# A change to a kernel

A Trainium2 kernel in raw Bass. Each change is traced through the code before it is run; then its result is given, and at the end why.

## The inputs

From the reference program:

~~~python
kernel_name = 'mk_flamingo_gated_d4_seqx_r8_942a25'
~~~

The reference program's inputs, by name, type and shape:

~~~text
x: float32 [32, 128, 128]
ctx_1024: float32 [32, 128, 128]
mask_BxSxS2_if1: int32 [32, 128, 128]
mask_1x1xSxS2_bf1: bool [1, 1, 128, 128]
g_xattn: float32 [4]
g_ffn: float32 [4]
L0_xattn_w_q: float32 [128, 128]
L0_xattn_w_k: float32 [128, 128]
L0_xattn_w_v: float32 [128, 128]
L0_xattn_w_o: float32 [128, 128]
L0_xattn_b_o: float32 [128]
L0_ffn_gate_w: float32 [8, 128]
L0_ffn_gate_bias: float32 [8]
L0_ffn_w1: float32 [8, 128, 128]
L0_ffn_w3: float32 [8, 128, 128]
L0_ffn_w2: float32 [8, 128, 128]
L0_ffn_sw1: float32 [256, 128]
L0_ffn_sw3: float32 [256, 128]
L0_ffn_sw2: float32 [128, 256]
L1_xattn_Wq: float32 [128, 128]
L1_xattn_bq: float32 [128]
L1_xattn_Wk: float32 [128, 128]
L1_xattn_bk: float32 [128]
L1_xattn_Wv: float32 [128, 128]
L1_xattn_bv: float32 [128]
L1_xattn_Wo: float32 [128, 128]
L1_xattn_bo: float32 [128]
L1_ffn_Wq: float32 [16, 64, 128]
L1_ffn_Wk: float32 [16, 64, 128]
L1_ffn_Wv: float32 [8, 64, 128]
L1_ffn_Ws: float32 [16, 8, 128]
L1_ffn_Wd: float32 [16, 8, 128]
L1_ffn_Wo: float32 [8, 128, 64]
L2_xattn_ig_kernel: float32 [384, 4]
L2_xattn_ig_bias: float32 [4]
L2_xattn_fg_kernel: float32 [384, 4]
L2_xattn_fg_bias: float32 [4]
L2_xattn_outnorm_weight: float32 [4, 32]
L2_ffn_w1: float32 [512, 128]
L2_ffn_conv_w: float32 [512, 1, 3]
L2_ffn_conv_b: float32 [512]
L2_ffn_w2: float32 [128, 512]
L3_xattn_Wq: float32 [128, 128]
L3_xattn_bq: float32 [128]
L3_xattn_Wk: float32 [128, 128]
L3_xattn_bk: float32 [128]
L3_xattn_Wv: float32 [128, 128]
L3_xattn_bv: float32 [128]
L3_xattn_Wo: float32 [128, 128]
L3_xattn_bo: float32 [128]
L3_xattn_W1: float32 [128, 512]
L3_xattn_b1: float32 [512]
L3_xattn_W2: float32 [512, 128]
L3_xattn_b2: float32 [128]
L3_xattn_ln1_g: float32 [128]
L3_xattn_ln1_b: float32 [128]
L3_xattn_ln2_g: float32 [128]
L3_xattn_ln2_b: float32 [128]
L3_ffn_gate_w: float32 [16, 128]
L3_ffn_bias_e: float32 [16]
L3_ffn_up_w: float32 [16, 64, 128]
L3_ffn_down_w: float32 [16, 128, 64]
L3_ffn_shared_up: float32 [256, 128]
L3_ffn_shared_down: float32 [128, 256]
~~~

## The kernel

This version passes the check below. Parts that the changes do not touch are left out, as marked.

~~~python
from contextlib import ExitStack
import numpy as np
import concourse.bass as bass
from concourse import mybir
F32 = mybir.dt.float32
BF16 = mybir.dt.bfloat16
I32 = mybir.dt.int32
U8 = mybir.dt.uint8
ALU = mybir.AluOpType
ACT = mybir.ActivationFunctionType
AX = mybir.AxisListType
B, S, D = 32, 128, 128
G = 2
LANES = 2
TURNS = B // (G * LANES)
T = G * S
H, DH = 16, 8
HQ = 4
NEG = -1.0e30
LN_EPS = 1e-5
E0, F0 = 8, 2
E1, D1 = 8, 64
NH2, DH2 = 4, 32
F2 = 512
# ... lines 25 to 36 left out
def weave(*lanes):
    heads = [[next(g), n, g] for n, g in enumerate(lanes)]
    while heads:
        head = min(heads, key=lambda h: (h[0], h[1]))
        beat = next(head[2], None)
# ... lines 42 to 50 left out
    def n(self, i, j=0):
        return i * self.per + j + 1
class Ticks:
# ... lines 54 to 57 left out
    def up(self, k):
        self.n[k] += 1
# ... lines 60 to 66 stand in the diff
        wq1=128, bq1=1, wk1=128, bk1=1, wv1=128, wo1=128,
        sq1=H * D1, sk1=H * D1, sv1=E1 * D1, sg1=2 * H * E1, so1=E1 * D1 // 128 * 128,
        gk2=3 * 2 * NH2, gb2=2 * NH2, nw2=128, cw1=F2, conv=3 * F2, cw2=F2,
# ... lines 70 to 73 left out
    at, cols = 0, {}
    for name, n in sizes.items():
        cols[name] = (at, n)
        at += n
    return cols, at
COLS, NCOLS = weight_columns()
BIAS_ROWS = dict(bo0=(0, 0), bv1=(0, 128), bo1=(0, 256), bv3=(0, 384), bo3=(32, 0), fb2_3=(32, 128), convb=(64, 0))
def b3(ap, n=G):
    return ap.rearrange("p (b c) -> p b c", b=n)
def bc(ap, axis, n):
    a = ap.unsqueeze(axis)
    shape = list(a.shape)
    shape[axis] = n
    return a.broadcast_to(shape)
def cols(n, width=128):
    return slice(n * width, (n + 1) * width)
def build(nc, x_in, ctx_in, ctxT_in, mask0_in, mask1_in, w_in, pick_in, out):
    with ExitStack() as ctx:
        def sb(name, cols, dt=F32, parts=128):
            return ctx.enter_context(nc.sbuf_tensor(name, [parts, cols], dt))
        def pair(name, cols, dt=F32):
            return [sb(f"{name}_{k}", cols, dt) for k in range(LANES)]
        def sem(name):
            return ctx.enter_context(nc.semaphore(name))
        def signal(name, per):
            return Signal([sem(f"{name}_{k}") for k in range(LANES)], per)
        s_w1, s_w2 = sem("w1_loaded"), sem("w2_loaded")
        s_setup, s_gates, s_rows = sem("setup"), sem("gates"), sem("rows")
        s_wsum, s_wtot, s_quant = sem("wsum"), sem("wtot"), sem("quant")
        ctx_ld, x_ld, out_st = signal("ctx_ld", 48), signal("x_ld", 16), signal("out_st", 16)
        x_up = signal("x_up", 8)
# ... lines 105 to 114 stand in the diff
        ac_ps, th_ok, h_ok = signal("ac_ps", 20), signal("th_ok", 10), signal("h_ok", 20)
        gp_ok, gT_ps, gT_ok = signal("gp_ok", 2), signal("gT_ps", 2), signal("gT_ok", 2)
        wd_ps, hw_ok = signal("wd_ps", 16), signal("hw_ok", 16)
        g1_ps, g1_ok, t1_ok = signal("g1_ps", 1), signal("g1_ok", 1), signal("t1_ok", 1)
        tile_ps, tile_ok = signal("tile_ps", 22), signal("tile_ok", 22)
        mv_ok, rc_ok, oa_ok, m4_ok = signal("mv_ok", 4), signal("rc_ok", 8), signal("oa_ok", 8), signal("m4_ok", 8)
        u_ok, uT_ps, uT_ok = signal("u_ok", 2), signal("uT_ps", 2), signal("uT_ok", 2)
        g2_ps, sp_ok, lf_ok, cu_ps = (signal(n, 1) for n in ("g2_ps", "sp_ok", "lf_ok", "cu_ps"))
        dg_ok, a_ps, an_ok, d_ok = (signal(n, 4) for n in ("dg_ok", "a_ps", "an_ok", "d_ok"))
        c_ps, c_ok, cT_ps, cT_ok = (signal(n, 4) for n in ("c_ps", "c_ok", "cT_ps", "cT_ok"))
# ... lines 125 to 131 stand in the diff
            return wt[:, start + a:start + (n if b is None else b)]
        m1_ld = sb("m1_ld", 128, U8)
        identb, ones, causb = sb("identb", 128, BF16), sb("ones", 128), sb("causb", 128, BF16)
        mb1 = sb("mb1", 128, BF16)
        onesb, rowsb = sb("onesb", 128, BF16), sb("rowsb", 512, BF16, 67)
        tg = sb("tg", 8)
        half = sb("half", 8)
        bq1s = sb("bq1s", 2)
        wstat = sb("wstat", 8)
        wconv = w("conv")
        w2b = w("cw1", 0, F2 // 2).bitcast(BF16)
        ident = w("ident")
        pick0b = sb("pick0b", E0, BF16)
        pick3b = sb("pick3b", E3 // 2 * 128, BF16, 3 * E3)
        qk = pair("qk", 2 * 8 * T)
# ... lines 147 to 149 left out
        m_ld, mb0 = pair("m_ld", T, I32), pair("mb0", T, BF16)
        x, ctxN, ctxT, xn, xnT = (pair(n, T) for n in ("x", "ctxN", "ctxT", "xn", "xnT"))
        va, oa = pair("va", G * H * (D1 + 1)), pair("oa", G * H * D1)
        pv1 = pair("pv1", G * E1 * D1)
        U = pair("U", E1 * D1)
        gs, gm, gt = (pair(n, G * 256) for n in ("gs", "gm", "gt"))
        prod = pair("prod", 2 * 1024)
        P, PT = pair("P", 2 * 512), pair("PT", 2 * 512)
        nm = pair("nm", 16)
# ... lines 159 to 165 stand in the diff
        gw1, gw2 = [o[:, 0:512] for o in oa], [o[:, 512:1024] for o in oa]
        r2 = [v[:, 0:G * F2 // 2].bitcast(BF16) for v in va]
# ... lines 168 to 174 stand in the diff
            return pe.matmul(acc, onesb[row:row + 3, :], rowsb[row:row + 3, col:col + n], start=False, stop=True)
        def pe_turn(pe, k, i, j, src, n):
# ... lines 177 to 180 left out
        def pe_small_attention(pe, k, i, s):
# ... lines 182 to 189 left out
            pe.matmul(bank(k, 0)[:, 0:T], wk, ctxT[k][:, :], start=True, stop=True).then_inc(k_ps[k], 1)
# ... lines 191 to 195 left out
            e.then_inc(v_ps[k], 1)
            yield t0 + 0.1 * span
            pe_turn(pe, k, i, (XN_A0, XN_A1)[s], xn[k], 2)
# ... lines 199 to 246 stand in the diff
                e = pe.transpose(bank(k, 0)[:, cols(b)], oa[k][:, cols(b)], ident)
            e.then_inc(oT_ps[k], 1)
            yield t0 + 0.95 * span
            pe.wait_ge(oT_ok[k], oT_ok.n(i, s))
            for b in range(G):
                o = bank(k, 1)[:, cols(b)]
# ... lines 253 to 258 stand in the diff
            pe_turn(pe, k, i, XN_M0, xn[k], 0)
            yield t0 + 0.1 * span
# ... lines 261 to 264 left out
            for n in range(E0 + F0):
# ... lines 266 to 270 left out
                first = 2 if n % 2 == 0 else 0
# ... lines 272 to 303 left out
        def pe_switched_attention(pe, k, i):
            t0, span = begins(k, i, SW), SPAN[SW]
            qA, kA = qk[k][:, 0:8 * T], qk[k][:, 8 * T:16 * T]
            v4 = va[k][:, :].rearrange("p (b h d) -> p b h d", b=G, h=H)
# ... lines 308 to 318 left out
            for n in range(16):
# ... lines 320 to 322 left out
                if n in (2, 3):
                    pe.wait_ge(tile_ok[k], tile_ok.n(i, 0 + n - 2))
                if n >= 4:
# ... lines 326 to 365 stand in the diff
                if b == 1:
                    pe.wait_ge(uT_ok[k], uT_ok.n(i, 0))
                for n in range(4):
                    e = pe.transpose(bank(k, 0)[:, cols(n)], U[k][:, cols(n)], ident)
# ... lines 370 to 377 left out
        def pe_mlstm(pe, k, i):
            t0, span = begins(k, i, ML), SPAN[ML]
            NGK = 2 * NH2
            v4 = va[k][:, 0:G * NH2 * (DH2 + 1)].rearrange("p (b h d) -> p b h d", b=G, h=NH2)
# ... lines 382 to 395 left out
            for s in range(6):
                slot = t0 + (0.3 + 0.09 * s) * span
# ... lines 398 to 549 left out
            pe_sum_tiles(pe, k, i, 1, "down3", hw_ok.n(i, 15))
        def pe_quantise(pe):
# ... lines 552 to 558 stand in the diff
                yield from pe_mixture0(pe, k, i)
                yield from pe_small_attention(pe, k, i, 1)
# ... lines 561 to 563 left out
                yield from pe_wide_attention(pe, k, i)
                yield from pe_mixture3(pe, k, i)
# ... lines 566 to 578 stand in the diff
            if u >= 2:
                act.wait_ge(o_ps[k], o_ps.n(i, n - 2))
            act.activation(PT[k][:, 512 * (u % 2):512 * (u % 2) + maps * 128], bank(k, 2)[:, 0:maps * 128],
                           ACT.Copy).then_inc(pT_ok[k], 1)
        def act_small_attention(act, k, i, s):
            stage = (A0, A1)[s]
# ... lines 585 to 605 stand in the diff
        def act_mixture0(act, k, i):
            t0, span = begins(k, i, M0), SPAN[M0]
            sc = gs[k][:, 0:G * E0]
            yield t0 + 0.08 * span
            act_turned(act, k, i, XN_M0, 0)
            for n in range(E0 + F0):
                if n == 1:
                    yield t0 + 0.13 * span
                    act.wait_ge(lg_ok[k], lg_ok.n(i))
                    act.activation(sc, sc, ACT.Exp).then_inc(sg_ok[k], 1)
                yield t0 + (0.12 + 0.055 * n) * span
                act.wait_ge(ac_ps[k], ac_ps.n(i, n))
                act.activation(th[k][n % 4][:, 0:T], bank(k, 2 if n % 2 == 0 else 0)[:, 0:T], ACT.Tanh,
                               scale=0.5).then_inc(th_ok[k], 1)
            yield t0 + 0.72 * span
            act_gates_turned(act, k, i, 0, 3 * E0)
        def act_gates_turned(act, k, i, s, rows):
            act.wait_ge(gT_ps[k], gT_ps.n(i, s))
            act.activation(gateT[k][0:rows, :], bank(k, 2)[:, 0:T // 2].bitcast(BF16)[0:rows, :], ACT.Copy).then_inc(gT_ok[k], 1)
        def act_switched_attention(act, k, i):
            t0, span = begins(k, i, SW), SPAN[SW]
            qA, kA = qk[k][:, 0:8 * T], qk[k][:, 8 * T:16 * T]
# ... lines 628 to 631 left out
            act.activation(gs[k][:, :], bank(k, 1)[:, :], ACT.Copy).then_inc(g1_ok[k], 1)
            for b in range(G):
                act.wait_ge(tile_ps[k], tile_ps.n(i, 0 + b))
                act.activation(pv1[k][:, cols(b, 512)], bank(k, 2 + b)[:, :], ACT.Copy, scale=0.5).then_inc(tile_ok[k], 1)
            act.wait_ge(g1_ok[k], g1_ok.n(i))
            act.activation(gt[k][:, :], gs[k][:, :], ACT.Tanh, scale=0.5).then_inc(t1_ok[k], 1)
            for n in range(16):
                yield t0 + (0.075 + 0.007 * n) * span
# ... lines 640 to 660 stand in the diff
                act.activation(pv1[k][:, cols(b, 512)], bank(k, 0)[:, :], ACT.Copy).then_inc(uT_ok[k], 1)
        def act_mlstm(act, k, i):
# ... lines 663 to 666 left out
            v4 = va[k][:, 0:G * NH2 * (DH2 + 1)].rearrange("p (b h d) -> p b h d", b=G, h=NH2)
# ... lines 668 to 673 left out
            act.activation(ab, ab, ACT.Exp, scale=-1.0).then_inc(at.up(k), 1)
# ... lines 675 to 678 left out
            for s in range(6):
                slot = t0 + (0.32 + 0.09 * s) * span
                if 1 <= s < 5:
# ... lines 682 to 686 left out
                    for b in range(G):
                        e = act.activation(P[k][:, 512 * (h % 2) + 128 * b:][:, 0:128], bank(k, h % 2)[:, cols(b)], ACT.Exp,
                                           bias=nm[k][:, 2 * h + b:2 * h + b + 1])
# ... lines 690 to 697 left out
        def act_conv_ffn(act, k, i):
# ... lines 699 to 702 left out
            for s in range(3):
                if s < 2:
                    yield t0 + (0.3 + 0.2 * s) * span
                    act.wait_ge(hb_ps[k], hb_ps.n(i, s))
                    act.activation(th[k][s], bank(k, 1 + s)[:, :], ACT.Tanh, scale=0.5).then_inc(hb_th[k], 1)
                if s >= 1:
# ... lines 709 to 711 left out
                    act.activation(r2T[k][:, cols(b, F2)], bank(k, 3)[:, 0:256].bitcast(BF16), ACT.Copy).then_inc(rT_ok[k], 1)
        def act_wide_attention(act, k, i):
            t0, span = begins(k, i, WA), SPAN[WA]
            qA, kA = qk[k][:, 0:T], qk[k][:, 8 * T:9 * T]
            yield t0 + 0.02 * span
            act.wait_ge(k_ps[k], k_ps.n(i, 2))
            act.activation(kA, bank(k, 0)[:, 0:T], ACT.Identity, bias=w("bk3")).then_inc(k_ok[k], 1)
            yield t0 + 0.12 * span
            act_turned(act, k, i, XN_WA, 2)
            yield t0 + 0.16 * span
# ... lines 722 to 728 stand in the diff
            act.wait_ge(oT_ps[k], oT_ps.n(i, 2))
            act.activation(oT[k][:, :], bank(k, 1)[:, 0:T], ACT.Copy).then_inc(oT_ok[k], 1)
            yield t0 + 0.67 * span
            act_turned(act, k, i, XN_WA2, 2)
            for n in range(4):
                yield t0 + (0.71 + 0.01 * n) * span
                act.wait_ge(tile_ps[k], tile_ps.n(i, 18 + n))
                act.activation(qk[k][:, cols(2 + n, T)], bank(k, (1, 3, 0, 2)[n])[:, 0:T], ACT.Relu,
                               bias=w("fb1_3", n, n + 1)).then_inc(tile_ok[k], 1)
# ... lines 738 to 797 left out
        def dve_top(dve, k, src, width, reps, mask, work1, work2, rev):
# ... lines 799 to 802 left out
            for rep in range(reps):
# ... lines 804 to 807 left out
                dve.tensor_tensor(a3, c3, bc(r, 2, width), ALU.is_equal).then_inc(vt.up(k), 1)
                yield
                dve.wait_ge(vt[k], vt.n[k])
                dve.tensor_tensor(a3, a3, bc(rev, 1, n), ALU.mult).then_inc(vt.up(k), 1)
                dve.wait_ge(vt[k], vt.n[k])
                dve.tensor_reduce(r, a3, AX.X, ALU.max).then_inc(vt.up(k), 1)
                yield
                dve.wait_ge(vt[k], vt.n[k])
                dve.tensor_tensor(a3, a3, bc(r, 2, width), ALU.is_equal).then_inc(vt.up(k), 1)
# ... lines 817 to 820 left out
                if rep == 0:
                    dve.tensor_copy(mask, work1).then_inc(vt.up(k), 1)
# ... lines 823 to 832 stand in the diff
                e = dve.tensor_scalar(m, m, -NEG / 10, None, ALU.min)
            e.then_inc(nm_ok[k], 1)
        def dve_small_attention(dve, k, i, s):
# ... lines 836 to 839 left out
            if s == 0:
# ... lines 841 to 846 left out
                dve.tensor_scalar(mb0[k][:, :], m_ld[k][:, :], 0.0, NEG, ALU.is_equal, ALU.mult)
# ... lines 848 to 887 stand in the diff
                              ALU.mult).then_inc(o_ok[k], 1)
        def dve_mixture0(dve, k, i):
            t0, span = begins(k, i, M0), SPAN[M0]
            ne = G * E0
# ... lines 892 to 962 left out
        def dve_switched_attention(dve, k, i):
# ... lines 964 to 1006 left out
            def mix_values(b, h):
                sums = []
                for hh in (h, h + 2):
                    p = product(bc(mix[:, b, 0, hh:hh + 2, :], 2, D1), bc(pv4[:, b, :, :], 1, 2), "p (h d e) -> p h d e",
                                h=2, e=E1)
                    sums.append((len(made) - 1, v4[:, b, hh:hh + 2, 0:D1], p))
                for s in sums:
                    total(*s)
            def mix_outputs(b, ex):
                sums = []
                for x_ in (ex, ex + 1):
                    p = product(o4[:, b, :, :], bc(sel[:, b, 1, :, x_], 1, D1), "p (d h) -> p d h", h=H)
                    sums.append((len(made) - 1, u3[:, x_, :], p))
                for s in sums:
                    total(*s)
            for n in range(4):
                yield t0 + (0.14 + 0.05 * n) * span
# ... lines 1024 to 1054 stand in the diff
                if n == 0:
                    dve.wait_ge(oa_ok[k], oa_ok.n(i, 7))
                    dve.wait_ge(m4_ok[k], m4_ok.n(i, 7))
                    dve.wait_ge(uT_ps[k], uT_ps.n(i, 0))
                mix_outputs(1, 2 * n)
            dve.memset(sm[k][:, 31:32], 0.0).then_inc(u_ok[k], 1)
            yield t0 + 0.995 * span
            dve_gated_add(dve, k, i, SW, Y_SW, 1)
        def dve_mlstm(dve, k, i):
# ... lines 1064 to 1069 left out
            v4 = va[k][:, 0:G * NH2 * (DH2 + 1)].rearrange("p (b h d) -> p b h d", b=G, h=NH2)
# ... lines 1071 to 1214 left out
        def dve_wide_attention(dve, k, i):
# ... lines 1216 to 1225 left out
            dve.wait_ge(v_ps[k], v_ps.n(i, 2))
            dve.tensor_copy(v3[:, :, 0:D], b3(bank(k, 1)[:, 0:T])).then_inc(v_ok[k], 1)
            yield t0 + 0.15 * span
            dve.wait_ge(xn_ok[k], xn_ok.n(i, XN_WA))
# ... lines 1230 to 1236 stand in the diff
            dve.wait_ge(o_ps[k], o_ps.n(i, 24))
            dve.reciprocal(rec, o3[:, :, D]).then_inc(vt.up(k), 1)
            dve.wait_ge(vt[k], vt.n[k])
            dve.tensor_tensor(b3(oa[k][:, 0:T]), o3[:, :, 0:D], bc(rec, 2, D), ALU.mult).then_inc(o_ok[k], 1)
# ... lines 1241 to 1250 left out
            dve.tensor_tensor(n3, n3, bc(w("g1_3"), 1, G), ALU.mult).then_inc(vt.up(k), 1)
# ... lines 1252 to 1326 left out
        def dve_setup(dve):
# ... lines 1328 to 1334 left out
            dve.wait_ge(s_w1, 48)
            dve.tensor_copy(identb[:, :], ident)
# ... lines 1337 to 1342 stand in the diff
            for m in range(3):
                pick = w("part3", m, m + 1)[0:67, :]
# ... lines 1345 to 1355 left out
            dve.memset(wstat[:, 0:1], 0.0).then_inc(s_setup, 1)
            dve.wait_ge(s_setup, 1)
        def dve_quantise(dve):
            steps = Ticks([sem("quant_step")])
            yield 60.0
            dve.wait_ge(s_w2, 16)
            dve.tensor_scalar(bq1s[:, 1:2], w("bq3"), D ** -0.5, None, ALU.mult)
            for n, name in enumerate(("cw1", "cw2")):
                c = 4 * n
                yield 60.0 + 2 * n
# ... lines 1366 to 1372 stand in the diff
                dve.tensor_scalar(w(name), w(name), wstat[:, c + 2:c + 3], ROUND, ALU.mult, ALU.add).then_inc(steps.up(0), 1)
                dve.wait_ge(steps[0], steps.n[0])
                dve.tensor_scalar(w(name), w(name), ROUND, 1.0, ALU.subtract, ALU.min).then_inc(steps.up(0), 1)
                dve.wait_ge(steps[0], steps.n[0])
                dve.tensor_scalar(w(name), w(name), -1.0, None, ALU.max).then_inc(steps.up(0), 1)
                dve.wait_ge(steps[0], steps.n[0])
            yield 65.0
            dve.tensor_scalar(wstat[:, 7:8], wstat[:, 4:5], 0.5, tg[:, 6:7], ALU.mult, ALU.mult)
            for c in range(3):
                dve.scalar_tensor_tensor(wconv[:, cols(c, F2)], w("cw1"), wstat[:, 0:1], wconv[:, cols(c, F2)], ALU.mult,
                                         ALU.mult).then_inc(steps.up(0), 1)
            dve.wait_ge(steps[0], steps.n[0])
# ... lines 1385 to 1426 left out
        def _(sp):
# ... lines 1428 to 1435 left out
            first = COLS["sq1"][0]
# ... lines 1437 to 1444 left out
            for i in range(TURNS):
                for k in range(LANES):
# ... lines 1447 to 1453 left out
                    sp.dma_start(out[n:n + G, :, :].rearrange("b t c -> t b c"), b3(y_st[k])).then_inc(out_st[k], 16)
            for k in range(LANES):
                sp.wait_ge(out_st[k], 16 * TURNS)
def pack_weights(v):
# ... lines 1458 to 1465 left out
    p = np.arange(128)
    f = {k: np.asarray(a) for k, a in v.items()}
    parts = dict(
# ... lines 1469 to 1475 stand in the diff
        pick0=np.tile(np.eye(E0, dtype=np.float32), (128 // E0, 1)),
        gates=row(np.concatenate([f["g_xattn"], f["g_ffn"]])),
# ... lines 1478 to 1507 left out
    rows = dict(bo0=f["L0_xattn_b_o"], bv1=f["L1_xattn_bv"], bo1=f["L1_xattn_bo"], bv3=f["L3_xattn_bv"],
# ... lines 1509 to 1517 left out
    ctx = np.asarray(inputs["ctx_1024"])
# ... lines 1519 to 1533 left out
~~~

## The check

Each version is built for the chip and then run in the instruction-level simulator with its race detector on. The run must end, and the outputs must be finite and agree with the reference within bounds. A version can fail by a data race, a semaphore race, a deadlock, NaN or inf, wrong values, a read of memory that it has not written, or a refusal by the build. The simulator fills memory that was never written with NaN and refuses most reads of bytes that still belong to an earlier tile.

## Change 1, to the kernel above

~~~diff
--- before.py
+++ after.py
@@ -60,7 +60,7 @@
         return self.sems[k]
 def weight_columns():
     sizes = dict(
-        ident=128, causal=128, triu=128, head16=H, rev8=8, rev4=4, rev16=16, rows=512, part3=3, pick0=E0,
+        ident=128, causal=128, triu=128, head4=4, rev8=8, rev4=4, rev16=16, rows=512, part3=3, pick0=E0,
         gates=8,
         wq0=128, wk0=128, wv0=128, wo0=128,
         gw0=E0, gb0=E0, w1_0=(E0 + F0) * 128, w3_0=(E0 + F0) * 128, w2_0=(E0 + F0) * 128,
@@ -105,10 +105,11 @@
         ve, pw = signal("ve", 11), signal("pw", 11)
         xn_ok, xnT_ps, xnT_ok = signal("xn_ok", 9), signal("xnT_ps", 9), signal("xnT_ok", 9)
         y_ps = signal("y_ps", 8)
-        k_ps, k_ok, km_ok = signal("k_ps", 3), signal("k_ok", 3), signal("km_ok", 8)
+        k_ps, k_ok = signal("k_ps", 3), signal("k_ok", 3)
         v_ps, v_ok = signal("v_ps", 3), signal("v_ok", 3)
         q_ps, q_ok = signal("q_ps", 3), signal("q_ok", 3)
-        s_ps, nm_ok, p_ok = signal("s_ps", 25), signal("nm_ok", 25), signal("p_ok", 25)
+        s_ps, nm_ok, p_ok = signal("s_ps", 13), signal("nm_ok", 13), signal("p_ok", 25)
+        ov_ok, ot_ps = signal("ov_ok", 4), signal("ot_ps", 4)
         pT_ps, pT_ok, o_ps = signal("pT_ps", 25), signal("pT_ok", 25), signal("o_ps", 25)
         o_ok, oT_ps, oT_ok = signal("o_ok", 5), signal("oT_ps", 3), signal("oT_ok", 3)
         lg_ps, lg_ok, sg_ok = signal("lg_ps", 2), signal("lg_ok", 1), signal("sg_ok", 2)
@@ -125,7 +126,7 @@
         h_ps, en_ok, ee_ok, hn_ok = (signal(n, 4) for n in ("h_ps", "en_ok", "ee_ok", "hn_ok"))
         hb_ps, hb_th, r2_ok, rT_ps, rT_ok = (signal(n, 2) for n in ("hb_ps", "hb_th", "r2_ok", "rT_ps", "rT_ok"))
         vt, at, = Ticks([sem(f"dve_step_{k}") for k in range(LANES)]), Ticks([sem(f"act_step_{k}") for k in range(LANES)])
-        banks = [ctx.enter_context(nc.psum_tensor(f"bank{i}", [128, 512], F32)) for i in range(8)]
+        banks = [ctx.enter_context(nc.psum_tensor(f"banks{i}", [128, 1024], F32)) for i in range(4)]
         wt = sb("w_sb", NCOLS)
         def w(name, a=0, b=None):
             start, n = COLS[name]
@@ -159,7 +160,8 @@
         st, mv, rs = pair("st", 6 * G), pair("mv", 2 * G), pair("rs", 16)
         sm, tp = pair("sm", 32), pair("tp", 64)
         y_st = [w("cw2", k * T, (k + 1) * T) for k in range(LANES)]
-        kT = [p[:, 0:T] for p in prod]
+        bkm = sb("bkm", 4)
+        oTu = [o[:, 1024:1536] for o in oa]
         qT = [g[:, 0:T] for g in gs]
         oT = xnT
         th = [[p[:, cols(n, 512)] for n in range(4)] for p in prod]
@@ -168,7 +170,9 @@
         r2T = [v[:, G * F2 // 2:G * F2].bitcast(BF16) for v in va]
         xqT = [g[:, 0:G * 130].rearrange("p (b t) -> p b t", t=130) for g in gt]
         def bank(k, n):
-            return banks[4 * k + n]
+            return banks[2 * k + n // 2][:, cols(n % 2, 512)]
+        def bank_pair(k):
+            return banks[2 * k][:, :]
         def add_bias(pe, acc, name):
             row, col = BIAS_ROWS[name]
             n = acc.shape[1]
@@ -199,48 +203,61 @@
             yield t0 + 0.12 * span
             pe.wait_ge(xnT_ok[k], xnT_ok.n(i, (XN_A0, XN_A1)[s]))
             pe.matmul(bank(k, 3)[:, 0:T], wq, xnT[k][:, :], start=True, stop=True).then_inc(q_ps[k], 1)
-            km = qk[k][:, :].rearrange("p (b h t) -> p b h t", b=G, h=H)
-            v4 = va[k][:, 0:G * H * (DH + 1)].rearrange("p (b h d) -> p b h d", b=G, h=H)
-            O = bank(k, 3)
-            for u in range(10):
-                slot = t0 + (0.16 + 0.075 * u) * span
-                n = 8 * s + u
-                if u < 8:
+            km = qk[k][:, 0:G * 512].rearrange("p (b n) -> p b n", b=G)
+            v4 = va[k][:, 0:G * H * 32].rearrange("p (b h d) -> p b h d", b=G, h=H)
+            def scores(p):
+                b, first = p // 2, 2 * (p % 2)
+                if p == 0:
+                    pe.wait_ge(q_ok[k], q_ok.n(i, s))
+                    pe.wait_ge(k_ok[k], k_ok.n(i, s))
+                    pe.wait_ge(v_ok[k], v_ok.n(i, s))
+                else:
+                    pe.wait_ge(p_ok[k], p_ok.n(i, 8 * s + 2 * p - 1))
+                for c in range(2):
+                    rows = cols(first + c, 32)
+                    pe.matmul(bank(k, c), qT[k][rows, cols(b)], km[rows, b, :], start=True, stop=False, skip_group_check=True)
+                mask = mb0[k][:, cols(b)] if s == 0 else mb1[:, :]
+                for c in range(2):
+                    e = pe.matmul(bank(k, c), identb[:, :], bc(mask, 1, HQ), start=False, stop=True, skip_group_check=True)
+                e.then_inc(s_ps[k], 1)
+            def values(u):
+                b, g = divmod(u, 4)
+                pe.wait_ge(pT_ok[k], pT_ok.n(i, 8 * s + u))
+                if u == 4:
+                    pe.wait_ge(ov_ok[k], ov_ok.n(i, 2 * s))
+                for j in range(HQ):
+                    e = pe.matmul(bank(k, 3)[32 * j:32 * j + 32, cols(g)], v4[:, b, HQ * g + j, :],
+                                  PT[k][:, 512 * (u % 2) + 128 * j:][:, 0:128], start=True, stop=True,
+                                  tile_position=(0, 32 * j))
+                e.then_inc(o_ps[k], 1)
+            def turn_out(b):
+                pe.wait_ge(ov_ok[k], ov_ok.n(i, 2 * s + b))
+                pe.wait_ge(pT_ok[k], pT_ok.n(i, 8 * s + 4 * b + 3))
+                for g in range(4):
+                    e = pe.transpose(bank(k, 2)[:, cols(g)], oTu[k][:, cols(g)], ident)
+                e.then_inc(ot_ps[k], 1)
+            for p in range(5):
+                slot, beat = t0 + (0.16 + 0.15 * p) * span, 0.15 * span
+                if p >= 1:
                     yield slot
-                    b, r = divmod(u, 4)
-                    if u == 0:
-                        pe.wait_ge(q_ok[k], q_ok.n(i, s))
-                    if u == 1:
-                        pe.wait_ge(v_ok[k], v_ok.n(i, s))
-                    if u >= 2:
-                        pe.wait_ge(p_ok[k], p_ok.n(i, n - 2))
-                    if b == 0:
-                        pe.wait_ge(km_ok[k], km_ok.n(i, 4 * s + r))
-                    o = bank(k, u % 2)[:, :]
-                    pe.matmul(o, qT[k][:, cols(b)], km[:, b, HQ * r:HQ * r + HQ, :], start=True, stop=False,
-                              skip_group_check=True)
-                    mask = mb0[k][:, cols(b)] if s == 0 else mb1[:, :]
-                    pe.matmul(o, identb[:, :], bc(mask, 1, HQ), start=False, stop=True,
-                              skip_group_check=True).then_inc(s_ps[k], 1)
-                if 1 <= u < 9:
-                    yield slot + 0.02 * span
-                    pe.wait_ge(p_ok[k], p_ok.n(i, n - 1))
-                    if u >= 2:
-                        pe.wait_ge(pT_ok[k], pT_ok.n(i, n - 2))
-                    for j in range(HQ):
-                        e = pe.transpose(bank(k, 2)[:, cols(j)], P[k][:, 512 * ((u - 1) % 2) + 128 * j:][:, 0:128], ident)
-                    e.then_inc(pT_ps[k], 1)
-                if u >= 2:
-                    yield slot + 0.04 * span
-                    b, r = divmod(u - 2, 4)
-                    pe.wait_ge(pT_ok[k], pT_ok.n(i, n - 2))
-                    if u == 6:
+                    if p == 3:
                         pe.wait_ge(o_ok[k], o_ok.n(i, 2 * s))
-                    for j in range(HQ):
-                        h = HQ * r + j
-                        e = pe.matmul(O[:, h * 9:h * 9 + 9], PT[k][:, 512 * (u % 2) + 128 * j:][:, 0:128], v4[:, b, h, :],
-                                      start=True, stop=True)
-                    e.then_inc(o_ps[k], 1)
+                    pe_turn_map(pe, k, i, 8 * s, 2 * p - 2)
+                if p < 4:
+                    yield slot + 0.1 * beat
+                    scores(p)
+                if p >= 1:
+                    yield slot + 0.35 * beat
+                    values(2 * p - 2)
+                    yield slot + 0.4 * beat
+                    pe_turn_map(pe, k, i, 8 * s, 2 * p - 1)
+                    yield slot + 0.75 * beat
+                    values(2 * p - 1)
+                if p == 2:
+                    yield slot + 0.95 * beat
+                    turn_out(0)
+            yield t0 + 0.9 * span
+            turn_out(1)
             yield t0 + 0.92 * span
             pe.wait_ge(o_ok[k], o_ok.n(i, 2 * s + 1))
             for b in range(G):
@@ -253,6 +270,13 @@
                 pe.matmul(o, oT[k][:, cols(b)], wo, start=True, stop=False)
                 e = add_bias(pe, o, ("bo0", "bo1")[s])
             e.then_inc(y_ps[k], 1)
+        def pe_turn_map(pe, k, i, first, u):
+            pe.wait_ge(p_ok[k], p_ok.n(i, first + u))
+            if u >= 1:
+                pe.wait_ge(pT_ok[k], pT_ok.n(i, first + u - 1))
+            for j in range(HQ):
+                e = pe.transpose(bank(k, 2)[:, cols(j)], P[k][:, 512 * (u % 2) + 128 * j:][:, 0:128], ident)
+            e.then_inc(pT_ps[k], 1)
         def pe_mixture0(pe, k, i):
             t0, span = begins(k, i, M0), SPAN[M0]
             yield t0 + 0.06 * span
@@ -326,40 +350,44 @@
                     pe.wait_ge(tile_ok[k], tile_ok.n(i, 2 + n - 4))
                 pe.matmul(bank(k, n % 4)[:, 0:T], w(("sq1", "sk1")[n % 2], n // 2 * 128, (n // 2 + 1) * 128), xnT[k][:, :],
                           start=True, stop=True).then_inc(tile_ps[k], 1)
-            for u in range(10):
-                slot = t0 + (0.34 + 0.058 * u) * span
-                if u < 8:
+            def scores(p):
+                b, half = divmod(p, 2)
+                if p == 0:
+                    pe.wait_ge(tile_ok[k], tile_ok.n(i, 17))
+                else:
+                    pe.wait_ge(p_ok[k], p_ok.n(i, 16 + 2 * p - 1))
+                for j in range(HQ):
+                    c = (HQ * half + j) * T + b * 128
+                    for r in range(2):
+                        rows = cols(r, 64)
+                        e = pe.matmul(bank(k, r)[:, cols(j)], qA[rows, c:c + 128], kA[rows, c:c + 128],
+                                      start=j == 0, stop=True, skip_group_check=True)
+                e.then_inc(s_ps[k], 1)
+            def values(u):
+                b, g = divmod(u, 4)
+                pe.wait_ge(pT_ok[k], pT_ok.n(i, 16 + u))
+                pe.wait_ge(mv_ok[k], mv_ok.n(i, 2 * b + g // 2))
+                if u >= 1:
+                    pe.wait_ge(oa_ok[k], oa_ok.n(i, u - 1))
+                for j in range(HQ):
+                    e = pe.matmul(bank(k, 3)[:, j * 65:j * 65 + 65], PT[k][:, 512 * (u % 2) + 128 * j:][:, 0:128],
+                                  v4[:, b, 8 * (g // 2) + 2 * j + g % 2, :], start=True, stop=True)
+                e.then_inc(o_ps[k], 1)
+            for p in range(5):
+                slot, beat = t0 + (0.34 + 0.116 * p) * span, 0.116 * span
+                if p >= 1:
                     yield slot
-                    b, g = divmod(u, 4)
-                    rows = slice(64 * (g % 2), 64 * (g % 2) + 64)
-                    if u == 0:
-                        pe.wait_ge(tile_ok[k], tile_ok.n(i, 17))
-                    if u >= 2:
-                        pe.wait_ge(p_ok[k], p_ok.n(i, 16 + u - 2))
-                    for j in range(HQ):
-                        c = (HQ * (g // 2) + j) * T + b * 128
-                        e = pe.matmul(bank(k, u % 2)[:, cols(j)], qA[rows, c:c + 128], kA[rows, c:c + 128],
-                                      start=j == 0, stop=True, skip_group_check=True)
-                    e.then_inc(s_ps[k], 1)
-                if 1 <= u < 9:
-                    yield slot + 0.01 * span
-                    pe.wait_ge(p_ok[k], p_ok.n(i, 16 + u - 1))
-                    if u >= 2:
-                        pe.wait_ge(pT_ok[k], pT_ok.n(i, 16 + u - 2))
-                    for j in range(HQ):
-                        e = pe.transpose(bank(k, 2)[:, cols(j)], P[k][:, 512 * ((u - 1) % 2) + 128 * j:][:, 0:128], ident)
-                    e.then_inc(pT_ps[k], 1)
-                if u >= 2:
-                    yield slot + 0.02 * span
-                    b, g = divmod(u - 2, 4)
-                    pe.wait_ge(pT_ok[k], pT_ok.n(i, 16 + u - 2))
-                    pe.wait_ge(mv_ok[k], mv_ok.n(i, 2 * b + g // 2))
-                    if u >= 3:
-                        pe.wait_ge(oa_ok[k], oa_ok.n(i, u - 3))
-                    for j in range(HQ):
-                        e = pe.matmul(bank(k, 3)[:, j * 65:j * 65 + 65], PT[k][:, 512 * (u % 2) + 128 * j:][:, 0:128],
-                                      v4[:, b, 8 * (g // 2) + 2 * j + g % 2, :], start=True, stop=True)
-                    e.then_inc(o_ps[k], 1)
+                    pe_turn_map(pe, k, i, 16, 2 * p - 2)
+                if p < 4:
+                    yield slot + 0.1 * beat
+                    scores(p)
+                if p >= 1:
+                    yield slot + 0.35 * beat
+                    values(2 * p - 2)
+                    yield slot + 0.4 * beat
+                    pe_turn_map(pe, k, i, 16, 2 * p - 1)
+                    yield slot + 0.75 * beat
+                    values(2 * p - 1)
             for b in range(G):
                 yield t0 + (0.8 + 0.17 * b) * span
                 pe.wait_ge(u_ok[k], u_ok.n(i, b))
@@ -552,7 +580,7 @@
             for n in range(2):
                 yield 60.0 + n
                 pe.wait_ge(s_wsum, n + 1)
-                pe.matmul(banks[7][:, 0:1], ones[:, :], wstat[:, 4 * n + 1:4 * n + 2], start=True, stop=True).then_inc(s_wtot, 1)
+                pe.matmul(bank(1, 3)[:, 0:1], ones[:, :], wstat[:, 4 * n + 1:4 * n + 2], start=True, stop=True).then_inc(s_wtot, 1)
         def pe_lane(pe, k):
             for i in range(TURNS):
                 yield from pe_small_attention(pe, k, i, 0)
@@ -566,13 +594,13 @@
         def act_turned(act, k, i, j, n):
             act.wait_ge(xnT_ps[k], xnT_ps.n(i, j))
             act.activation(xnT[k][:, :], bank(k, n)[:, 0:T], ACT.Copy).then_inc(xnT_ok[k], 1)
-        def act_map(act, k, i, n, u, bank_, maps):
-            act.wait_ge(nm_ok[k], nm_ok.n(i, n))
+        def act_map(act, k, i, n, pair, u, bank_, maps):
+            act.wait_ge(nm_ok[k], nm_ok.n(i, pair))
             if u >= 2:
                 act.wait_ge(pT_ps[k], pT_ps.n(i, n - 2))
             for j in range(maps):
-                e = act.activation(P[k][:, 512 * (u % 2) + 128 * j:][:, 0:128], bank_[:, cols(j)], ACT.Exp,
-                                   bias=nm[k][:, 4 * (u % 4) + j:4 * (u % 4) + j + 1])
+                m = 4 * (u % 4) + j
+                e = act.activation(P[k][:, 512 * (u % 2) + 128 * j:][:, 0:128], bank_[:, cols(j)], ACT.Exp, bias=nm[k][:, m:m + 1])
             e.then_inc(p_ok[k], 1)
         def act_map_turned(act, k, i, n, u, maps):
             act.wait_ge(pT_ps[k], pT_ps.n(i, n))
@@ -585,21 +613,40 @@
             t0, span = begins(k, i, stage), SPAN[stage]
             yield t0 + 0.02 * span
             act.wait_ge(k_ps[k], k_ps.n(i, s))
-            act.activation(kT[k], bank(k, 0)[:, 0:T], ACT.Identity, bias=0.0 if s == 0 else w("bk1")).then_inc(k_ok[k], 1)
+            km = qk[k][:, 0:G * 512].rearrange("p (b j t) -> p b j t", b=G, j=HQ)
+            for j in range(HQ):
+                e = act.activation(km[:, :, j, :], b3(bank(k, 0)[:, 0:T]), ACT.Identity, scale=w("head4", j, j + 1),
+                                   bias=0.0 if s == 0 else bkm[:, j:j + 1])
+            e.then_inc(k_ok[k], 1)
             yield t0 + 0.11 * span
             act_turned(act, k, i, (XN_A0, XN_A1)[s], 2)
             yield t0 + 0.14 * span
             act.wait_ge(q_ps[k], q_ps.n(i, s))
             act.activation(qT[k], bank(k, 3)[:, 0:T], ACT.Identity, scale=DH ** -0.5,
                            bias=0.0 if s == 0 else bq1s[:, 0:1]).then_inc(q_ok[k], 1)
-            for u in range(9):
-                slot = t0 + (0.19 + 0.075 * u) * span
-                if u < 8:
-                    yield slot
-                    act_map(act, k, i, 8 * s + u, u, bank(k, u % 2), HQ)
-                if u >= 1:
-                    yield slot + 0.03 * span
-                    act_map_turned(act, k, i, 8 * s + u - 1, u - 1, HQ)
+            def gather_out(b):
+                act.wait_ge(o_ps[k], o_ps.n(i, 8 * s + 4 * b + 3))
+                act.activation(oTu[k], bank(k, 3), ACT.Copy).then_inc(ov_ok[k], 1)
+            for p in range(5):
+                slot, beat = t0 + (0.16 + 0.15 * p) * span, 0.15 * span
+                if p >= 1:
+                    yield slot + 0.15 * beat
+                    act_map_turned(act, k, i, 8 * s + 2 * p - 2, 2 * p - 2, HQ)
+                if p < 4:
+                    yield slot + 0.45 * beat
+                    act_map(act, k, i, 8 * s + 2 * p, 4 * s + p, 2 * p, bank(k, 0), HQ)
+                if p >= 1:
+                    yield slot + 0.6 * beat
+                    act_map_turned(act, k, i, 8 * s + 2 * p - 1, 2 * p - 1, HQ)
+                if p < 4:
+                    yield slot + 0.65 * beat
+                    act_map(act, k, i, 8 * s + 2 * p + 1, 4 * s + p, 2 * p + 1, bank(k, 1), HQ)
+                if p == 2:
+                    yield slot + 0.8 * beat
+                    gather_out(0)
+            yield t0 + 0.885 * span
+            act.wait_ge(ot_ps[k], ot_ps.n(i, 2 * s))
+            gather_out(1)
             yield t0 + 0.93 * span
             act.wait_ge(oT_ps[k], oT_ps.n(i, s))
             act.activation(oT[k][:, :], bank(k, 0)[:, 0:T], ACT.Copy).then_inc(oT_ok[k], 1)
@@ -640,21 +687,31 @@
                 act.wait_ge(tile_ps[k], tile_ps.n(i, 2 + n))
                 act.activation((qA, kA)[n % 2][:, cols(n // 2, T)], bank(k, n % 4)[:, 0:T], ACT.Copy,
                                scale=(D1 ** -0.5, 1.0)[n % 2]).then_inc(tile_ok[k], 1)
-            for u in range(10):
-                slot = t0 + (0.355 + 0.058 * u) * span
-                if u < 8:
-                    yield slot
-                    act_map(act, k, i, 16 + u, u, bank(k, u % 2), HQ)
-                if 1 <= u < 9:
-                    yield slot + 0.015 * span
-                    act_map_turned(act, k, i, 16 + u - 1, u - 1, HQ)
-                if u >= 2:
-                    yield slot + 0.03 * span
-                    b, g = divmod(u - 2, 4)
-                    act.wait_ge(rc_ok[k], rc_ok.n(i, u - 2))
-                    o3 = bank(k, 3)[:, 0:HQ * 65].rearrange("p (h d) -> p h d", h=HQ)
-                    dst = oa[k][:, :].rearrange("p (b g j r d) -> p b g j r d", b=G, g=2, j=HQ, r=2)[:, b, g // 2, :, g % 2, :]
-                    act.activation(dst, o3[:, :, 0:D1], ACT.Copy).then_inc(oa_ok[k], 1)
+            def keep_out(u):
+                b, g = divmod(u, 4)
+                act.wait_ge(rc_ok[k], rc_ok.n(i, u))
+                o3 = bank(k, 3)[:, 0:HQ * 65].rearrange("p (h d) -> p h d", h=HQ)
+                dst = oa[k][:, :].rearrange("p (b g j r d) -> p b g j r d", b=G, g=2, j=HQ, r=2)[:, b, g // 2, :, g % 2, :]
+                act.activation(dst, o3[:, :, 0:D1], ACT.Copy).then_inc(oa_ok[k], 1)
+            for p in range(5):
+                slot, beat = t0 + (0.34 + 0.116 * p) * span, 0.116 * span
+                if p >= 1:
+                    yield slot + 0.15 * beat
+                    act_map_turned(act, k, i, 16 + 2 * p - 2, 2 * p - 2, HQ)
+                if p < 4:
+                    yield slot + 0.45 * beat
+                    act_map(act, k, i, 16 + 2 * p, 8 + p, 2 * p, bank(k, 0), HQ)
+                if p >= 1:
+                    yield slot + 0.5 * beat
+                    keep_out(2 * p - 2)
+                    yield slot + 0.6 * beat
+                    act_map_turned(act, k, i, 16 + 2 * p - 1, 2 * p - 1, HQ)
+                if p < 4:
+                    yield slot + 0.65 * beat
+                    act_map(act, k, i, 16 + 2 * p + 1, 8 + p, 2 * p + 1, bank(k, 1), HQ)
+                if p >= 1:
+                    yield slot + 0.9 * beat
+                    keep_out(2 * p - 1)
             for b in range(G):
                 yield t0 + (0.81 + 0.17 * b) * span
                 act.wait_ge(uT_ps[k], uT_ps.n(i, b))
@@ -722,7 +779,7 @@
             act.wait_ge(q_ps[k], q_ps.n(i, 2))
             act.activation(qA, bank(k, 3)[:, 0:T], ACT.Identity, scale=D ** -0.5, bias=bq1s[:, 1:2]).then_inc(q_ok[k], 1)
             yield t0 + 0.25 * span
-            act_map(act, k, i, 24, 0, bank(k, 0), G)
+            act_map(act, k, i, 24, 12, 0, bank(k, 0), G)
             yield t0 + 0.3 * span
             act_map_turned(act, k, i, 24, 0, G)
             yield t0 + 0.42 * span
@@ -823,10 +880,10 @@
                 else:
                     dve.tensor_tensor(mask, mask, work1, ALU.add).then_inc(vt.up(k), 1)
                 yield
-        def dve_max(dve, k, i, n, u, b_, maps, clamp):
-            m = nm[k][:, 4 * (u % 4):4 * (u % 4) + maps]
+        def dve_max(dve, k, i, n, first, scores, maps, clamp):
+            m = nm[k][:, first:first + maps]
             dve.wait_ge(s_ps[k], s_ps.n(i, n))
-            e = dve.tensor_reduce(m, b3(b_[:, 0:maps * 128], maps), AX.X, ALU.max, negate=True)
+            e = dve.tensor_reduce(m, b3(scores[:, 0:maps * 128], maps), AX.X, ALU.max, negate=True)
             if clamp:
                 e.then_inc(vt.up(k), 1)
                 dve.wait_ge(vt[k], vt.n[k])
@@ -848,40 +905,29 @@
             else:
                 dve.wait_ge(x_up[k], x_up.n(i, stage - 1))
             next(ln)
-            v4 = va[k][:, 0:G * H * (DH + 1)].rearrange("p (b h d) -> p b h d", b=G, h=H)
+            v4 = va[k][:, 0:G * H * 32].rearrange("p (b h d) -> p b h d", b=G, h=H)
+            dve.memset(va[k][:, 0:G * H * 32], 0.0).then_inc(vt.up(k), 1)
+            dve.wait_ge(vt[k], vt.n[k])
             dve.memset(v4[:, :, :, DH], 1.0)
-            yield t0 + 0.03 * span
-            dve.wait_ge(k_ok[k], k_ok.n(i, s))
-            km = qk[k][:, :].rearrange("p (b h t) -> p b h t", b=G, h=H)
-            for h in range(4):
-                e = dve.tensor_scalar(km[:, :, h, :], b3(kT[k]), w("head16", h, h + 1), None, ALU.mult)
-            e.then_inc(km_ok[k], 1)
+            dve.wait_ge(v_ps[k], v_ps.n(i, s))
+            dve.tensor_copy(v4[:, :, :, 0:DH].rearrange("p b h d -> p (b h) d"),
+                            bank(k, 1)[:, 0:T].rearrange("p (n d) -> p n d", d=DH)).then_inc(v_ok[k], 1)
             yield t0 + 0.05 * span
             next(ln, None)
-            for r in range(1, 4):
-                yield t0 + (0.08 + 0.03 * r) * span
-                for h in range(4 * r, 4 * r + 4):
-                    e = dve.tensor_scalar(km[:, :, h, :], b3(kT[k]), w("head16", h, h + 1), None, ALU.mult)
-                e.then_inc(km_ok[k], 1)
-                if r == 1:
-                    dve.wait_ge(v_ps[k], v_ps.n(i, s))
-                    dve.tensor_copy(v4[:, :, :, 0:DH].rearrange("p b h d -> p (b h) d"),
-                                    bank(k, 1)[:, 0:T].rearrange("p (n d) -> p n d", d=DH)).then_inc(v_ok[k], 1)
-            O = bank(k, 3)
-            o3 = O[:, 0:H * 9].rearrange("p (h d) -> p h d", h=H)
-            for u in range(8):
-                yield t0 + (0.18 + 0.075 * u) * span
-                dve_max(dve, k, i, 8 * s + u, u, bank(k, u % 2), HQ, s == 0)
-                if u == 5:
-                    yield t0 + (0.23 + 0.075 * u) * span
-                    dve_small_out(dve, k, i, s, 0, o3)
+            for p in range(4):
+                yield t0 + (0.16 + 0.15 * p + 0.045) * span
+                dve_max(dve, k, i, 4 * s + p, 8 * (p % 2), bank_pair(k), 8, s == 0)
+                if p == 3:
+                    yield t0 + (0.16 + 0.15 * p + 0.05) * span
+                    dve_small_out(dve, k, i, s, 0)
             yield t0 + 0.91 * span
-            dve_small_out(dve, k, i, s, 1, o3)
+            dve_small_out(dve, k, i, s, 1)
             yield t0 + 0.99 * span
             dve_gated_add(dve, k, i, stage, (Y_A0, Y_A1)[s], 1)
-        def dve_small_out(dve, k, i, s, b, o3):
+        def dve_small_out(dve, k, i, s, b):
             rec = sm[k][:, cols(b, H)]
-            dve.wait_ge(o_ps[k], o_ps.n(i, 8 * s + 4 * b + 3))
+            o3 = bank(k, 2).rearrange("p (h d) -> p h d", h=H)
+            dve.wait_ge(ot_ps[k], ot_ps.n(i, 2 * s + b))
             dve.reciprocal(rec, o3[:, :, DH]).then_inc(vt.up(k), 1)
             dve.wait_ge(vt[k], vt.n[k])
             dve.tensor_tensor(oa[k][:, cols(b)].rearrange("p (h d) -> p h d", h=H), o3[:, :, 0:DH], bc(rec, 2, DH),
@@ -1024,31 +1070,40 @@
                 mix_values(0, 4 * n)
                 if n % 2:
                     dve.memset(sm[k][:, 31:32], 0.0).then_inc(mv_ok[k], 1)
-            for u in range(10):
-                slot = t0 + (0.35 + 0.058 * u) * span
-                if u < 8:
-                    yield slot
-                    dve_max(dve, k, i, 16 + u, u, bank(k, u % 2), HQ, False)
-                if u >= 2:
-                    yield slot + 0.01 * span
-                    b, g = divmod(u - 2, 4)
-                    o3 = bank(k, 3)[:, 0:HQ * 65].rearrange("p (h d) -> p h d", h=HQ)
-                    rec = sm[k][:, cols(u % 4, HQ)]
-                    m4 = gm[k][:, :].rearrange("p (b s g j r e) -> p b s g j r e", b=G, s=2, g=2, j=HQ, r=2)[:, b, 1, g // 2, :, g % 2, :]
-                    dve.wait_ge(o_ps[k], o_ps.n(i, 16 + u - 2))
-                    dve.reciprocal(rec, o3[:, :, D1]).then_inc(rc_ok[k], 1)
-                    dve.wait_ge(rc_ok[k], rc_ok.n(i, u - 2))
-                    dve.tensor_tensor(m4, m4, bc(rec, 2, E1), ALU.mult).then_inc(m4_ok[k], 1)
-                yield slot + 0.02 * span
-                if u < 4:
-                    mix_values(1, 4 * u)
-                    if u % 2:
-                        dve.memset(sm[k][:, 31:32], 0.0).then_inc(mv_ok[k], 1)
-                elif 6 <= u < 10:
-                    if u == 6:
+            def denominators(u):
+                b, g = divmod(u, 4)
+                o3 = bank(k, 3)[:, 0:HQ * 65].rearrange("p (h d) -> p h d", h=HQ)
+                rec = sm[k][:, cols(u % 4, HQ)]
+                m4 = gm[k][:, :].rearrange("p (b s g j r e) -> p b s g j r e", b=G, s=2, g=2, j=HQ, r=2)[:, b, 1, g // 2, :, g % 2, :]
+                dve.wait_ge(o_ps[k], o_ps.n(i, 16 + u))
+                dve.reciprocal(rec, o3[:, :, D1]).then_inc(rc_ok[k], 1)
+                dve.wait_ge(rc_ok[k], rc_ok.n(i, u))
+                dve.tensor_tensor(m4, m4, bc(rec, 2, E1), ALU.mult).then_inc(m4_ok[k], 1)
+            for p in range(5):
+                slot, beat = t0 + (0.34 + 0.116 * p) * span, 0.116 * span
+                if p < 4:
+                    yield slot + 0.3 * beat
+                    dve_max(dve, k, i, 8 + p, 8 * (p % 2), bank_pair(k), 8, False)
+                if p >= 1:
+                    yield slot + 0.45 * beat
+                    denominators(2 * p - 2)
+                yield slot + 0.5 * beat
+                if p < 2:
+                    mix_values(1, 8 * p)
+                elif p >= 3:
+                    if p == 3:
                         dve.wait_ge(oa_ok[k], oa_ok.n(i, 3))
                         dve.wait_ge(m4_ok[k], m4_ok.n(i, 3))
-                    mix_outputs(0, 2 * (u - 6))
+                    mix_outputs(0, 4 * (p - 3))
+                if p >= 1:
+                    yield slot + 0.85 * beat
+                    denominators(2 * p - 1)
+                yield slot + 0.9 * beat
+                if p < 2:
+                    mix_values(1, 8 * p + 4)
+                    dve.memset(sm[k][:, 31:32], 0.0).then_inc(mv_ok[k], 1)
+                elif p >= 3:
+                    mix_outputs(0, 4 * (p - 3) + 2)
             dve.memset(sm[k][:, 31:32], 0.0).then_inc(u_ok[k], 1)
             for n in range(4):
                 yield t0 + (0.92 + 0.015 * n) * span
@@ -1230,7 +1285,7 @@
             dve.wait_ge(xnT_ps[k], xnT_ps.n(i, XN_WA))
             dve.scalar_tensor_tensor(xn[k][:, :], ctxN[k][:, :], 2.0, xn[k][:, :], ALU.mult, ALU.add).then_inc(vt.up(k), 1)
             yield t0 + 0.23 * span
-            dve_max(dve, k, i, 24, 0, bank(k, 0), G, False)
+            dve_max(dve, k, i, 12, 0, bank(k, 0), G, False)
             yield t0 + 0.36 * span
             o3 = bank(k, 3)[:, 0:258].rearrange("p (b d) -> p b d", b=2)
             rec = sm[k][:, 0:G]
@@ -1337,6 +1392,8 @@
             dve.tensor_copy(causb[:, :], w("causal"))
             dve.tensor_scalar(mb1[:, :], m1_ld[:, :], 0.0, NEG, ALU.is_equal, ALU.mult)
             dve.tensor_scalar(bq1s[:, 0:1], w("bq1"), DH ** -0.5, None, ALU.mult)
+            for j in range(HQ):
+                dve.tensor_tensor(bkm[:, j:j + 1], w("bk1"), w("head4", j, j + 1), ALU.mult)
             dve.tensor_copy(pick0b[:, :], w("pick0"))
             dve.tensor_copy(pick3b[:, :], pick_ld)
             dve.tensor_copy(part, rest).then_inc(s_rows, 1)
@@ -1366,7 +1423,7 @@
                 dve.tensor_reduce(wstat[:, c + 1:c + 2], w(name), AX.X, ALU.add, apply_absolute_value=True).then_inc(s_wsum, 1)
                 yield 61.0 + 2 * n
                 dve.wait_ge(s_wtot, n + 1)
-                dve.tensor_scalar(wstat[:, c:c + 1], banks[7][:, 0:1], 1.0 / (D * F2), 1e-5, ALU.mult, ALU.max).then_inc(steps.up(0), 1)
+                dve.tensor_scalar(wstat[:, c:c + 1], bank(1, 3)[:, 0:1], 1.0 / (D * F2), 1e-5, ALU.mult, ALU.max).then_inc(steps.up(0), 1)
                 dve.wait_ge(steps[0], steps.n[0])
                 dve.reciprocal(wstat[:, c + 2:c + 3], wstat[:, c:c + 1]).then_inc(steps.up(0), 1)
                 dve.wait_ge(steps[0], steps.n[0])
@@ -1469,7 +1526,7 @@
         ident=np.eye(128, dtype=np.float32),
         causal=np.where(p[None, :] <= p[:, None], 0.0, NEG).astype(np.float32),
         triu=(p[:, None] <= p[None, :]).astype(np.float32),
-        head16=(p[:, None] // DH == np.arange(H)[None, :]).astype(np.float32),
+        head4=(p[:, None] % 32 // DH == np.arange(4)[None, :]).astype(np.float32),
         rev8=row(np.arange(8, 0, -1, dtype=np.float32)), rev4=row(np.arange(4, 0, -1, dtype=np.float32)),
         rev16=row(np.arange(16, 0, -1, dtype=np.float32)),
         rows=np.zeros((128, 512), np.float32), part3=(p[:, None] % 32 == np.arange(3)[None, :]).astype(np.float32),
~~~

### Trace

1. The diff, in order.
- `head16` becomes `head4` (4 weight columns).
- `km_ok` is dropped. `s_ps` and `nm_ok` go from 25 to 13 per turn. `ov_ok` and `ot_ps` are new, 4 per turn.
- `banks` becomes four tensors `[128, 1024]`; `bank` slices halves, and `bank_pair` spans banks 0 and 1.
- `kT` is removed; `bkm` and `oTu` (`oa` columns 1024:1536) are added.
- PE small attention: `scores(p)`, `values(u)`, `turn_out(b)`, with waits on `p_ok`, `pT_ok`, `ov_ok`, `o_ok`; new `pe_turn_map`.
- PE switched attention gets the same paired loop; the quantiser uses `bank(1, 3)`.
- ACT: `act_map` takes a `pair` index; small attention writes `km` and gains `gather_out`; switched attention gains `keep_out`.
- DVE: `dve_max` covers 8 maps, `va` is zeroed, `dve_small_out` reads bank 2, the switched loop is paired, wide attention uses index 12, and setup writes `bkm`.
- Host: `head4` data.

2. Counts. Small attention issues 4 score increments per `s`, switched 4, wide 1: 4+4+4+1 = 13, matching `signal("s_ps", 13)`, with indices 4s+p, 8+p and 12. `ov_ok` and `ot_ps`: 2 batches times 2 stages = 4. `p_ok` stays at 8+8+8+1 = 25. These agree.

3. Are the shapes of the new layout right? `km` is `qk[:, 0:1024]`, viewed as b=2, n=512 by PE and b=2, j=4, t=128 by ACT: the same bytes. With `rows = cols(first + c, 32)`, bank c column block j holds head 4·(first+c)+j, and u = 2p+c gives g = first+c. `values(u)` puts head 4g+j at partitions 32j..32j+31, columns g·128. After `pe.transpose(bank(k, 2)[:, cols(g)], oTu...)` the head sits at column (4g+j)·32, which is what `rearrange("p (h d) -> p h d", h=H)` with d=32 reads. Column 8 carries the ones. Arithmetic is consistent.

4. Are the zero columns of `v4` written? `dve.memset(va[k][:, 0:G * H * 32], 0.0)` covers 1024 of 2080 columns. The following `dve.wait_ge(vt[k], vt.n[k])` orders it before the ones and the copy, and PE waits on `v_ok` in `scores(0)`. No unwritten read here. `bkm` is written in setup before the `s_setup` increment.

5. Do the score banks get overwritten while read? `scores(p)` for p≥1 waits `p_ok.n(i, 8 * s + 2 * p - 1)`, the second map of pair p−1, whose ACT read followed `nm_ok`, hence the DVE read of the pair. For p=0 the waits on `q_ok`, `k_ok`, `v_ok` cover bank 0 (k), bank 1 (v) and bank 3 (q). The `nm` slots agree: `8 * (p % 2)` against `4 * (u % 4) + j` with u=2p, 2p+1.
A read over two banks in one instruction is allowed, as the Trainium skill's "Advanced Engine Details and Errata" states.

6. Trips of the small-attention loop for i=0, s=0, lane k, on all three queues.
- p=0: PE `scores(0)` brings `s_ps` to 1. DVE `dve_max` index 0 waits for 1, then `nm_ok` = 1. ACT makes maps 0 and 1.
- p=1: PE turns map 0, runs `scores(1)` (`s_ps` = 2), `values(0)`, turns map 1, `values(1)`. ACT turns 0, maps 2, turns 1, maps 3. DVE index 1 waits for 2. All are met.
- p=2: PE turns map 2, `scores(2)` (`s_ps` = 3), `values(2)`, turns map 3, `values(3)`, then `turn_out(0)`. ACT turns 2, maps 4, turns 3, maps 5, then `gather_out(0)` on `o_ps` = 4. That raises `ov_ok` to 1, so `turn_out(0)` runs and `ot_ps` becomes 1. DVE index 2 waits for 3. All are met.

7. p=3: can bank 2 be reused while DVE reads the turned outputs? PE guards it:
`if p == 3:` / `pe.wait_ge(o_ok[k], o_ok.n(i, 2 * s))`
comes first in the trip, ahead of `pe_turn_map(pe, k, i, 8 * s, 4)` and ahead of `scores(3)`. The target is `o_ok` ≥ 1. The hazard on the bytes is closed, but who supplies that increment, and when?

8. The supplier is `dve_small_out(dve, k, i, s, 0)`, whose last instruction carries `.then_inc(o_ok[k], 1)`. In the DVE loop at p=3 the order is:
`dve_max(dve, k, i, 4 * s + p, 8 * (p % 2), bank_pair(k), 8, s == 0)`
then `if p == 3:`, a yield, and `dve_small_out(dve, k, i, s, 0)`.
`dve_max` begins with `dve.wait_ge(s_ps[k], s_ps.n(i, n))`, n=3, so it waits for `s_ps` ≥ 4.

9. The fourth `s_ps` increment comes only from `scores(3)` on PE, behind the `o_ok` wait of step 7. The cycle: PE waits `o_ok` ≥ 1 before `scores(3)`; DVE waits `s_ps` ≥ 4 before `dve_small_out(0)`. At that point `s_ps` is 3 and `o_ok` is 0.

10. Could another increment break it? `o_ok` is 5 per turn: two per small attention and one in wide attention (`b3(oa[k][:, 0:T])...then_inc(o_ok[k], 1)`), which is later in the turn. The semaphores are per lane, so the other lane gives nothing. `s_ps` has no other early source: switched and wide scores come after this stage on the same PE lane. Could `weave` reorder? It picks among generators but each generator runs in its own written order, and both orders in question lie inside one generator for PE and one for DVE. The yield times (DVE p=3 at 0.16+0.45+0.045, small_out at +0.05) keep the same order. The cycle stays closed.

11. Remaining places. Switched attention: DVE at p issues `dve_max(8+p)` before `denominators(2p-2)`, while PE `scores(p)` waits only on `p_ok`, and `values(2p-2)` with its `oa_ok` wait comes after `scores(p)`. No such cycle there. Scores rows starting at partition 96 carry no `tile_position`; the skill's "TensorE: Matmul & The Clock Gate" lists 0/32/64/96 as legal starts for 32-row tiles, so the printed lines give no refusal. The moved `v_ps` wait on DVE precedes the second `next(ln, None)`; PE issues `v_ps` before `pe_turn`, though the lines before it are left out.

12. Weighing. Data layout, counters and bank reuse hold up. The one fault is certain on every schedule and met in the first turn's first attention stage: PE's `o_ok` wait precedes `scores(3)`, and DVE's wait for `scores(3)` precedes the instruction that raises `o_ok`. The forecast is a deadlock, with no output produced.

Verdict before the run: it deadlocks (chance of passing: 3 in 100).

### Result

The version deadlocked.

~~~text
DeadlockException: Deadlock detected!
simulate(): machine quiescent with 29 timeline(s) still parked — deadlock:
  core 0 I-12343: parked on SemWait { wait: SyncWait { sync_type: semaphore, id: 150, ant_name: Some("pT_ps_0"), wait_mode: sem_ge_imm, wait_value: Some(5), wait_reg: None }, receive_overhead_ns: 4 }
  core 0 I-130: parked on SemWait { wait: SyncWait { sync_type: semaphore, id: 156, ant_name: Some("o_ok_0"), wait_mode: sem_ge_imm, wait_value: Some(1), wait_reg: None }, receive_overhead_ns: 12 }
  core 0 I-19433: parked on SemWait { wait: SyncWait { sync_type: semaphore, id: 140, ant_name: Some("s_ps_0"), wait_mode: sem_ge_imm, wait_value: Some(4), wait_reg: None }, receive_overhead_ns: 7 }
[cut]
~~~

## Trying a fix

Steps 7 to 9 found this fault. I-130, parked on `o_ok_0` ≥ 1, fits the PE wait at p=3; I-19433, on `s_ps_0` ≥ 4, fits `dve_max`; I-12343, on `pT_ps_0` ≥ 5, is ACT awaiting map 4. The other timelines are cut.

~~~diff
--- before.py
+++ after.py
@@ -916,9 +916,9 @@
             next(ln, None)
             for p in range(4):
+                if p == 3:
+                    yield t0 + 0.605 * span
+                    dve_small_out(dve, k, i, s, 0)
                 yield t0 + (0.16 + 0.15 * p + 0.045) * span
                 dve_max(dve, k, i, 4 * s + p, 8 * (p % 2), bank_pair(k), 8, s == 0)
-                if p == 3:
-                    yield t0 + (0.16 + 0.15 * p + 0.05) * span
-                    dve_small_out(dve, k, i, s, 0)
             yield t0 + 0.91 * span
             dve_small_out(dve, k, i, s, 1)
~~~

`dve_small_out(0)` needs only `ot_ps` from `turn_out(0)` in trip 2, so `o_ok` rises before DVE asks for the fourth `s_ps`, and bank 2 stays guarded. Its time, 0.605, lies between `turn_out(0)` at 0.6025 and the PE wait at 0.61, which keeps the two lanes' queue orders consistent. No count changes. The remaining risk is a fault hidden behind the deadlock: the wider `va` memset or the earlier `v_ps` wait, both beside left-out lines. Chance of passing: 80 in 100.

The patched version passed the check.

The run confirms that `dve_small_out(0)` ahead of `dve_max` of p=3 removes the deadlock in the simulator; the patched version was not run on a chip. The patch cures the fault: bank 2 stays guarded and the paired maps stay. It gives up only the written place of the output step behind that `dve_max`. By the code, the cycle within a lane would also open with `scores(3)` ahead of the `o_ok` wait and the turn of map 4 on PE. That was not run, and the yield times would have to keep the two lanes' queue orders consistent.

## Why change 1 failed

Each engine meets its waits in written order, so a wait whose supplier stands behind that same wait's own consequence is never met. The rule comes from the code, and the message confirms it.

In the earlier kernel PE issued its scores of u=6 before its `o_ok` wait, and `dve_small_out` followed `dve_max` of u=5, so no cycle arose.

A chip would hang too: the Trainium skill's "Debugging Trainium Hangs" names unsatisfiable semaphore waits as a cause (chip not run).

The trace in hindsight. The forecast was right, and steps 8 and 9 decided it. The pass of the patched version settles, in the simulator, step 3's layout, step 4's zeroing and step 11's doubts on row starts and the switched loop, since those lines are unchanged. Step 11 left the lines before `v_ps` open as unprinted; the pass shows no fault there in the simulator.

To carry over. When a loop is regrouped and a wait for a buffer's release moves ahead of a producer step, or the releasing instruction moves later on its own engine, check that the releasing instruction on the other engine does not stand behind a wait for that same producer step.
